# A change to a kernel

A Trainium2 kernel in raw Bass. Each change is traced through the code before it is run; then its result is given, and at the end why.

## The inputs

The reference program's inputs, by name, type and shape:

~~~text
L0_attn_x: float32 [1, 4096, 256]
L0_attn_W_in: float32 [1024, 256]
L0_attn_conv_w: float32 [512, 1, 4]
L0_attn_conv_b: float32 [512]
L0_attn_W_x: float32 [48, 512]
L0_attn_W_dt: float32 [512, 16]
L0_attn_b_dt: float32 [512]
L0_attn_A_log: float32 [512, 16]
L0_attn_D_param: float32 [512]
L0_attn_W_out: float32 [256, 512]
L0_ffn_base_W: float32 [256, 256]
L0_ffn_base_b: float32 [256]
L0_ffn_disc_mu: float32 [8, 256]
L0_ffn_disc_sigma: float32 [8, 256]
L0_ffn_down_W: float32 [8, 256, 64]
L0_ffn_down_b: float32 [8, 64]
L0_ffn_up_W: float32 [8, 64, 256]
L0_ffn_up_b: float32 [8, 256]
L0_ffn_conv_W: float32 [8, 256, 256]
L0_ffn_conv_b: float32 [8, 256]
L1_attn_W_Q: float32 [256, 256]
L1_attn_W_K: float32 [256, 256]
L1_attn_W_V: float32 [256, 256]
L1_attn_W_O: float32 [256, 256]
L1_ffn_centroids: float32 [8, 256]
L1_ffn_ln_g: float32 [8, 256]
L1_ffn_ln_b: float32 [8, 256]
L1_ffn_w1: float32 [8, 1024, 256]
L1_ffn_b1: float32 [8, 1024]
L1_ffn_w2: float32 [8, 256, 1024]
L1_ffn_b2: float32 [8, 256]
~~~

## The kernel

This version passes the check below. Parts that the changes do not touch are left out, as marked.

~~~python
from contextlib import ExitStack
import concourse.bass as bass
from concourse import mybir
F32 = mybir.dt.float32
BF16 = mybir.dt.bfloat16
I32 = mybir.dt.int32
U32 = mybir.dt.uint32
ALU = mybir.AluOpType
ACT = mybir.ActivationFunctionType
AXX = mybir.AxisListType.X
P = 128
L = 4096
DM = 256
# ... lines 14 to 20 left out
NC = L // TC
TT = L // P
# ... lines 23 to 25 left out
def prime(sp, sems):
    for sem in sems:
        sp.sem_inc(sem, PRIMED)
class Mem:
# ... lines 30 to 36 left out
    def sb(self, name, shape, dt=F32):
        return self.stack.enter_context(self.nc.sbuf_tensor(name, shape, dt))
    def ps(self, name, shape, dt=F32):
        return self.stack.enter_context(self.nc.psum_tensor(name, shape, dt))
    def sem(self, name):
        self.sems.append(self.stack.enter_context(self.nc.semaphore(name)))
        return self.sems[-1]
    def clear_sems(self):
        with self.nc.Block() as block:
            @block.gpsimd
            def _(pool):
                pool.sem_clear(range(self.sems[0].num, self.sems[-1].num + 1))
def mixer_front(nc, S, D, keep):
    bc_parts = keep["bc_parts"]
    with Mem(nc) as m:
        xT = m.sb("s1_xT", [P, KD, L])
# ... lines 53 to 86 left out
        with nc.Block() as block:
            @block.sync
            def _(sp):
# ... lines 90 to 96 left out
                sp.dma_start(xT[:, :, TC:L], x_from[:, :, TC:L]).then_inc(rest_loaded, 16)
                with sp.Fori(0, NC) as c:
                    for d in range(ND):
                        sp.wait_ge(z_ready, c * ND + (Z0 + d + 1))
                        sp.dma_start(D["sz"][d * P:(d + 1) * P, bass.ds(c * TC, TC)], sz[:, d, :]).then_inc(z_out[d], 16)
                        sp.wait_ge(u_ready, c * ND + (U0 + d + 1))
                        sp.dma_start(D["u"][d * P:(d + 1) * P, bass.ds(c * TC, TC)], u[:, d, :]).then_inc(u_out[d], 16)
                    for d in range(ND):
                        sp.wait_ge(delta_ready, PRIMED + c * ND + (d + 1))
                        sp.dma_start(D["delta"][d * P:(d + 1) * P, bass.ds(c * TC, TC)],
# ... lines 107 to 112 left out
            def _(pe):
                pe.wait_ge(loaded, 16 * LOADS)
                with pe.Fori(0, NC) as c:
                    for n in range(2 * ND):
# ... lines 117 to 120 left out
                        for k in range(KD):
                            mm = nc.tensor.matmul(p_proj[n % ND][:], w_in[:, k, n * P:(n + 1) * P],
                                                  xT[:, k, bass.ds(c * TC, TC)], start=k == 0, stop=k == KD - 1)
# ... lines 124 to 138 left out
            def _(act):
# ... lines 140 to 144 left out
                with act.Fori(0, NC) as c:
# ... lines 146 to 162 left out
                    nc.scalar.copy(bc_parts[0:2 * NS, bass.ds(c * TC, TC)], p_x[0:2 * NS, :]).then_inc(hi_ready, 1)
# ... lines 164 to 168 left out
                    nc.scalar.copy(bc_parts[2 * NS:4 * NS, bass.ds(c * TC, TC)], bc_mid[:])
# ... lines 170 to 182 left out
            def _(dve):
# ... lines 184 to 186 left out
                with dve.Fori(0, NC) as c:
# ... lines 188 to 199 left out
                    nc.vector.tensor_tensor(bc_rest[:], p_x[0:2 * NS, :], bc_parts[0:2 * NS, bass.ds(c * TC, TC)],
                                            ALU.subtract).then_inc(rest_ready, 1)
                    dve.wait_ge(mid_ready, c + 1)
                    nc.vector.tensor_tensor(bc_parts[4 * NS:6 * NS, bass.ds(c * TC, TC)], bc_rest[:], bc_mid[:],
# ... lines 204 to 220 left out
def set_identity(pool, tile, cleared, done):
    n = tile.shape[0]
# ... lines 223 to 225 left out
    nc_pool.affine_select(out=tile[:], in_=tile[:], compare_op=ALU.not_equal, fill=1.0, base=0,
                          pattern=[[-1, n]], channel_multiplier=1).then_inc(done, 1)
def mixer_scan(nc, S, D, keep):
# ... lines 229 to 231 left out
    Q = ND * NG
    RH, RA, RP = 4, 2, 4
    with Mem(nc) as m:
# ... lines 235 to 259 left out
        with nc.Block() as block:
            @block.sync
            def _(sp):
                prime(sp, yz_out)
                def load(c, d):
                    at = (slice(d * P, (d + 1) * P), bass.ds(c * TC, TC))
# ... lines 266 to 268 left out
                def store(c, d):
                    sp.dma_start(D["yz"][d * P:(d + 1) * P, bass.ds(c * TC, TC)], yz[:, d, :]).then_inc(yz_out[d], 16)
# ... lines 271 to 377 left out
            def _(pe):
                def spread(c, g):
                    for j in range(2 * GN):
# ... lines 381 to 383 left out
                        nc.tensor.matmul(p_rep[k % RP][:], sel[:, row, :], bc_parts[:, bass.ds(c * TC, TC)],
# ... lines 385 to 413 left out
class NormRing:
    N0 = FREE * JT
    def __init__(self, m, S, tag, of=None):
# ... lines 417 to 435 left out
    def wait_free(self, eng, c, n):
        eng.wait_ge(self.norm_ready, c * JT + (n + 1) * JT)
    def wait_normed(self, eng, c, n):
        eng.wait_ge(self.norm_ready, c * JT + (self.N0 + (n + 1) * JT))
# ... lines 440 to 458 left out
def mixer_out(nc, S, D, keep):
    xn, xt = keep["xn"], keep["xt"]
    with Mem(nc) as m:
# ... lines 462 to 471 left out
        with nc.Block() as block:
            @block.sync
            def _(sp):
                def load(c, n):
                    sp.dma_start(yz[n % 2][:], D["yz"].rearrange("(k p) n -> p k n", p=P)[
                        :, :, bass.ds((c + n) * TC, TC)]).then_inc(chunk_in[n % 2], 16)
                    sp.dma_start(xin[n % 2][:], D["x"][bass.ds((c + n) * TC, TC), :].rearrange(
                        "(j p) n -> p j n", p=P)).then_inc(chunk_in[n % 2], 16)
                sp.dma_start(w_out[:], D["w_out"].rearrange("(k p) n -> p k n", p=P)).then_inc(w_loaded, 16)
                load(0, 0)
                load(0, 1)
                with sp.Fori(0, NC - 3, 2) as c:
                    for n in (2, 3):
                        sp.wait_ge(R.sum_ready, c * JT + (PRIMED + (n - 1) * JT))
                        load(c, n)
            @block.gpsimd
            def _(pool):
                set_identity(pool, ident, cleared, ident_ready)
                pool.sem_inc(kept, FREE)
                with pool.Fori(0, NC - 1, 2) as c:
                    for n in range(2):
                        R.wait_normed(pool, c, n)
                        pool.tensor_copy(xn[:, bass.ds((c + n) * JT, JT), :], R.y[n][:]).then_inc(kept, 1)
# ... lines 495 to 518 left out
            def _(act):
                def take(c, n):
                    take_turned(act, c, n, xt, p_t, turned, turn_taken)
                act.sem_inc(turn_taken, 2)
                act.wait_ge(R.eps_ready, 1)
                R.scalar_std(act, 0, 0)
                with act.Fori(0, NC - 3, 2) as c:
                    R.scalar_std(act, c, 1)
                    take(c, 0)
                    R.scalar_std(act, c, 2)
                    take(c, 1)
                R.scalar_std(act, NC - 2, 1)
                take(NC - 2, 0)
                take(NC - 2, 1)
# ... lines 533 to 565 left out
def take_turned(act, c, n, xt, p_t, turned, turn_taken):
    for j in range(JT):
        act.wait_ge(turned, c * JT + (n * JT + j + 1))
        act.copy(xt[:, :, bass.ds((c * JT + (n * JT + j)) * P, P)],
# ... lines 570 to 572 left out
def adapter(nc, S, D, keep):
    xn, xt = keep["xn"], keep["xt"]
    with Mem(nc) as m:
# ... lines 576 to 604 left out
        with nc.Block() as block:
            @block.sync
            def _(sp):
                sp.dma_start(disc[:], D["disc"].rearrange("(k p) n -> p k n", p=P)).then_inc(w_loaded, 16)
                sp.dma_start(base[:], D["base"].rearrange("(k p) n -> p k n", p=P)).then_inc(w_loaded, 16)
                sp.dma_start(bias[R1:R1 + 1, 0, :], D["base_b"]).then_inc(w_loaded, 16)
                sp.wait_ge(chosen, 1)
                e = sp.value_load(choice[0:1, 0:1], min_val=0, max_val=E0 - 1)
                sp.dma_start(down[:], D["down"].rearrange("e (k p) n -> p (e k) n", p=P)[
                    :, bass.ds(e * KD, KD), :]).then_inc(e_loaded, 16)
                sp.dma_start(up[:], D["up"].rearrange("e (k p) n -> p (e k) n", p=P)[
                    :, bass.ds(e * KD, KD), :]).then_inc(e_loaded, 16)
                sp.dma_start(outm[:], D["outm"].rearrange("e (k p) n -> p (e k) n", p=P)[
                    :, bass.ds(e * KD, KD), :]).then_inc(e_loaded, 16)
                sp.dma_start(down_b[:], D["down_b"][bass.ds(e * R1, R1), :]).then_inc(e_loaded, 16)
                sp.dma_start(bias[R1:R1 + 1, 1, :], D["outm_b"][bass.ds(e, 1), :]).then_inc(e_loaded, 16)
            @block.gpsimd
            def _(pool):
                set_identity(pool, ident, cleared, ident_ready)
                pool.sem_inc(kept, FREE)
                def take_x(c, n):
                    pool.tensor_copy(xs[n % 2][:], xt[:, :, bass.ds((c + n) * TC, TC)]).then_inc(x_taken, 1)
                def keep_norm(c, n):
                    R.wait_normed(pool, c, n)
                    pool.tensor_copy(xn[:, bass.ds((c + n) * JT, JT), :], R.y[n][:]).then_inc(kept, 1)
                take_x(0, 0)
                take_x(0, 1)
                with pool.Fori(0, NC - 3, 2) as c:
                    for n in range(2):
                        pool.wait_ge(out_ready, c * JT + (n + 1) * JT)
                        take_x(c, n + 2)
                        keep_norm(c, n)
                keep_norm(NC - 2, 0)
                keep_norm(NC - 2, 1)
# ... lines 639 to 685 left out
            def _(act):
# ... lines 687 to 692 left out
                def take(c, n):
                    act.wait_ge(x_taken, c + (n + 1))
                    take_turned(act, c, n, xt, p_t, turned, turn_taken)
# ... lines 696 to 712 left out
            def _(dve):
# ... lines 714 to 717 left out
                for k in range(KD):
                    for c in range(NC):
                        st = nc.vector.bn_stats(bst[:, k, c, :], xt[:, k, c * TC:(c + 1) * TC])
                st.then_inc(step, 1)
                dve.wait_ge(step, 1)
                for k in range(KD):
                    st = nc.vector.bn_aggr(mv[:, k, :], bst[:, k, :, :].rearrange("p c s -> p (c s)"))
                st.then_inc(step, 1)
                dve.wait_ge(step, 2)
                dve.wait_ge(w_loaded, 48)
                for k in range(KD):
# ... lines 729 to 731 left out
                    st = nc.vector.tensor_tensor(iv[:, k, :], disc[:, k, E0:2 * E0], disc[:, k, E0:2 * E0], ALU.mult)
                st.then_inc(step, 1)
                dve.wait_ge(step, 3)
                nc.vector.reciprocal(iv[:], iv[:]).then_inc(step, 1)
                for k in range(KD):
                    st = nc.vector.scalar_tensor_tensor(out=t[:, k, :], in0=disc[:, k, 0:E0], scalar=vec[:, k, 0:1],
                                                        in1=disc[:, k, 0:E0], op0=ALU.add, op1=ALU.mult)
                st.then_inc(step, 1)
                dve.wait_ge(step, 5)
                for k in range(KD):
                    st = nc.vector.tensor_scalar(t[:, k, :], t[:, k, :], vec[:, k, 1:2], None, ALU.add)
                st.then_inc(step, 1)
# ... lines 744 to 759 left out
                def add(c, n):
                    if n:
                        R.wait_free(dve, c, n)
                    for j in range(JT):
                        dve.wait_ge(out_ready, c * JT + (n * JT + j + 1))
                        nc.vector.tensor_tensor(R.s[n % 2][:, j, :], p_o[j][:, 0:DM], xn[:, c * JT + (n * JT + j), :],
# ... lines 766 to 779 left out
NH = 16
DH = DM // NH
COMBOS = [(0, 0), (0, 1), (0, 2), (1, 0), (1, 1), (2, 0)]
SR = len(COMBOS) * DH
VW = 32
def qkv(nc, S, D, keep):
    xt, v_all = keep["xt"], keep["v_all"]
    with Mem(nc) as m:
# ... lines 788 to 799 left out
        with nc.Block() as block:
            @block.sync
            def _(sp):
                prime(sp, [v_mm, low_ready, *qk_out[0], *qk_out[1]])
                sp.dma_start(w_qk[:], D["w_qk"].rearrange("(k p) n -> p k n", p=P)).then_inc(w_loaded, 16)
                sp.dma_start(w_v[:], D["w_v"].rearrange("(k p) n -> p k n", p=P)).then_inc(w_loaded, 16)
                with sp.Fori(0, NC - 1, 2) as c:
                    for par in range(2):
                        for t in range(4):
                            sp.wait_ge(low_ready, PRIMED + c * 4 + (par * 4 + t + 1))
                            row = (t // 2) * 3 * DM + (t % 2) * P
                            sp.dma_start(D["qk"].rearrange("(a r) n -> r a n", r=DM)[
                                (t % 2) * P:(t % 2 + 1) * P, (t // 2) * 3:(t // 2) * 3 + 3,
                                bass.ds((c + par) * TC, TC)], parts[par][t][:]).then_inc(qk_out[par][t], 16)
                for par in range(2):
                    for t in range(4):
                        sp.wait_ge(qk_out[par][t], PRIMED + 16 * NC // 2)
            @block.gpsimd
            def _(pool):
                def take_x(c, n):
                    pool.tensor_copy(xs[n % 2][:], xt[:, :, bass.ds((c + n) * TC, TC)]).then_inc(x_taken, 1)
                def low_parts(c, n):
                    for t in range(4):
                        pool.wait_ge(mid_ready, c * 4 + (n * 4 + t + 1))
                        pool.tensor_tensor(parts[n][t][:, 2, :], rest[t][:], parts[n][t][:, 1, :],
                                           ALU.subtract).then_inc(low_ready, 1)
                take_x(0, 0)
                take_x(0, 1)
                with pool.Fori(0, NC - 3, 2) as c:
                    for n in range(2):
                        low_parts(c, n)
                        pool.wait_ge(v_mm, c * JT + (PRIMED + (n + 1) * JT))
                        pool.sem_inc(gate, 1)
                        take_x(c, n + 2)
                low_parts(NC - 2, 0)
                low_parts(NC - 2, 1)
            @block.tensor
            def _(pe):
                pe.wait_ge(w_loaded, 32)
                with pe.Fori(0, NC - 1, 2) as c:
                    for par in range(2):
                        pe.wait_ge(x_taken, c + (par + 1))
                        for t in range(4):
                            pe.wait_ge(rest_ready, c * 4 + (par * 4 + t + 1))
                            for k in range(KD):
                                mm = nc.tensor.matmul(p_qk[t][:], w_qk[:, k, t * P:(t + 1) * P], xs[par][:, k, :],
                                                      start=k == 0, stop=k == KD - 1)
                            mm.then_inc(qk_mm, 1)
                        for j in range(JT):
                            pe.wait_ge(v_taken, c * JT + (par * JT + j + 1))
                            for k in range(KD):
                                mm = nc.tensor.matmul(p_v[j % 2][:, 0:DM], xs[par][:, k, j * P:(j + 1) * P],
                                                      w_v[:, k, :], start=k == 0, stop=k == KD - 1)
                            mm.then_inc(v_mm, 1)
            @block.scalar
            def _(act):
                act.sem_inc(v_taken, 2)
                with act.Fori(0, NC - 1, 2) as c:
                    for par in range(2):
                        for t in range(4):
                            act.wait_ge(qk_mm, c * 4 + (par * 4 + t + 1))
                            act.wait_ge(qk_out[par][t], PRIMED + c * 8)
                            nc.scalar.copy(parts[par][t][:, 0, :], p_qk[t][:]).then_inc(hi_ready, 1)
                        for j in range(JT):
                            i = par * JT + j
                            act.wait_ge(rest_ready, c * 4 + (4 + i + 1))
                            nc.scalar.copy(parts[par][j][:, 1, :], rest[j][:]).then_inc(mid_ready, 1)
                            act.wait_ge(v_mm, PRIMED + c * JT + (i + 1))
                            nc.scalar.copy(v_all[:, :, c * JT + i, :],
                                           p_v[j % 2][:, 0:DM].rearrange("p (h d) -> p h d", h=NH)).then_inc(v_taken, 1)
            @block.vector
            def _(dve):
                dve.sem_inc(rest_ready, 4)
                with dve.Fori(0, NC - 1, 2) as c:
                    for par in range(2):
                        for t in range(4):
                            k = par * 4 + t
                            dve.wait_ge(hi_ready, c * 4 + (k + 1))
                            dve.wait_ge(low_ready, PRIMED + c * 4 + max(k - 3, 0))
                            nc.vector.tensor_tensor(rest[t][:], p_qk[t][:], parts[par][t][:, 0, :],
                                                    ALU.subtract).then_inc(rest_ready, 1)
def attention(nc, S, D, keep):
    v_all, att = keep["v_all"], keep["att"]
    NB = 3
    R1B, R2B, RPT = 3, 3, 8
    QUADS = [(Q, g) for Q in range(NC) for g in range(Q + 1)]
    LAST = {Q: max(b for b, x in enumerate(QUADS) if x[0] == Q) for Q in range(NC)}
    NQ = len(QUADS)
# ... lines 888 to 896 left out
    STACK_IN = 16 * 2 * len(COMBOS)
    def count(h, per, more=0):
        return h[0] * per + (h[1] * per + more)
    def turns(h, per):
        return h[0] * (per // NB) + (h[1] // NB + 1) * per
    def comb_of(b):
        return next((Q for Q in range(NC - 1) if LAST[Q] + 2 == b), None)
    with Mem(nc) as m:
        qs = [m.sb(f"s6_qs{i}", [P, L], BF16) for i in range(NB)]
        ks = [m.sb(f"s6_ks{i}", [P, L], BF16) for i in range(NB)]
        vh = [m.sb(f"s6_vh{i}", [P, TT, VW]) for i in range(NB)]
        pt = [m.sb(f"s6_pt{i}", [P, TC]) for i in range(RPT)]
        oT = [m.sb(f"s6_oT{i}", [P, TC]) for i in range(2)]
        rec = [m.sb(f"s6_rec{i}", [P, JT]) for i in range(2)]
        mx = m.sb("s6_mx", [P, TT, NC])
        negm = m.sb("s6_negm", [P, TT])
        m_rest = m.sb("s6_m_rest", [TT, P])
        m_parts = m.sb("s6_m_parts", [TT, 3, P], BF16)
        identb = m.sb("s6_identb", [P, P], BF16)
        ident = m.sb("s6_ident", [P, P])
        comb = m.sb("s6_comb", [P, VW])
        mask1 = m.sb("s6_mask1", [P, P], BF16)
        mask2 = m.sb("s6_mask2", [P, TC], BF16)
        p_1 = [m.ps(f"s6_p_1{i}", [P, TC]) for i in range(R1B)]
        p_2 = [m.ps(f"s6_p_2{i}", [P, TC]) for i in range(R2B)]
        p_oT = m.ps("s6_p_oT", [P, TC])
# ... lines 923 to 935 stand in the diff
                prime(sp, [pv_done, misc_mm])
                def send_maxima(h, buf):
                    sp.wait_ge(mp_ready, count(h, 1, 1))
# ... lines 939 to 944 stand in the diff
                        send_maxima((r, i), i % NB)
            @block.gpsimd
            def _(pool):
# ... lines 948 to 959 stand in the diff
                pool.wait_ge(const_step, 3)
                pool.affine_select(out=identb[:], in_=identb[:], compare_op=ALU.not_equal, fill=1.0, base=0,
                                   pattern=[[-1, P]], channel_multiplier=1).then_inc(const_step, 1)
                pool.memset(mask1[:], 0.0).then_inc(const_step, 1)
                pool.memset(mask2[:], NEG).then_inc(const_step, 1)
                pool.memset(comb[:], 0.0).then_inc(const_step, 1)
                pool.wait_ge(const_step, 7)
                pool.affine_select(out=mask1[:], in_=mask1[:], compare_op=ALU.is_ge, fill=NEG, base=0,
                                   pattern=[[-1, P]], channel_multiplier=1).then_inc(const_step, 1)
                pool.affine_select(out=mask2[:, TC - P:], in_=mask2[:, TC - P:], compare_op=ALU.is_gt, fill=0.0,
                                   base=0, pattern=[[-1, P]], channel_multiplier=1).then_inc(const_step, 1)
                for j in range(P // VW):
# ... lines 972 to 977 stand in the diff
                    for i in range(NB):
                        load(n + i, i, True)
                load(NH - 1, (NH - 1) % NB, True)
            @block.tensor
            def _(pe):
                def first_pass(h, buf, x):
                    i, kc = TILES1[x]
                    last = kc == i // 4
                    w = (i % 4 + 1) * P if last else TC
                    pe.wait_ge(s1_taken, count(h, S1, x + 1))
                    mm = nc.tensor.matmul(p_1[x % R1B][:, 0:w], qs[buf][0:SR, i * P:(i + 1) * P],
                                          ks[buf][0:SR, kc * TC:kc * TC + w], start=True, stop=not last)
                    if last:
                        mm = nc.tensor.matmul(p_1[x % R1B][:, w - P:w], identb[:], mask1[:], start=False, stop=True)
                    mm.then_inc(s1_mm, 1)
                def second_pass(h, buf, b, x):
# ... lines 994 to 999 left out
                    mm = nc.tensor.matmul(p[:, off:TC], ks[buf][0:SR + 3, t * P:(t + 1) * P],
                                          qs[buf][0:SR + 3, Q * TC + off:(Q + 1) * TC], start=True, stop=t < 4 * Q)
# ... lines 1002 to 1006 left out
                def values(h, buf, b):
# ... lines 1008 to 1010 left out
                    for x in range(4):
                        t, k = 4 * g + x, 4 * b + x
                        off = (t - 4 * Q) * P if Q and t > 4 * Q else 0
                        pe.wait_ge(exp_ready, count(h, 4 * NQ, R2B + k + 1))
                        mm = nc.tensor.matmul(p_oT[x * VW:(x + 1) * VW, off:TC], vh[buf][:, t, :],
                                              pt[k % RPT][:, off:TC], start=g == 0, stop=g == Q)
                    mm.then_inc(pv_done, 1)
                def combine(h, Q, use):
                    pe.wait_ge(oT_taken, count(h, NC, Q + 2))
                    pe.wait_ge(misc_taken, count(h, MISC, use))
                    for j in range(JT):
                        mm = nc.tensor.matmul(p_c[:, j, 0:DH + 1], oT[Q % 2][:, j * P:(j + 1) * P],
                                              comb[:, 0:DH + 1], start=True, stop=True)
                    mm.then_inc(misc_mm, 1)
                def turn_maxima(h, use):
                    pe.wait_ge(s1_taken, count(h, S1, R1B + S1))
                    pe.wait_ge(misc_taken, use)
                    nc.tensor.transpose(p_mT, negm[:], ident[:]).then_inc(misc_mm, 1)
                def head(h, ahead):
                    after, buf, nxt = (h[0], h[1] + 1), h[1], (h[1] + 1) % NB
# ... lines 1031 to 1044 stand in the diff
                        if comb_of(b) is not None:
                            combine(h, comb_of(b), use)
                            use += 1
                        if b == TURN_AT and ahead:
                            turn_maxima(after, count(h, MISC, use))
# ... lines 1050 to 1061 stand in the diff
                head((NH - 1, 0), False)
            @block.scalar
            def _(act):
                def head(h):
                    for b, (Q, g) in enumerate(QUADS):
                        for x in range(4):
                            k = 4 * b + x
                            off = (4 * g + x - 4 * Q) * P if Q and g == Q else 0
                            act.wait_ge(s2_mm, count(h, 4 * NQ, k + 1))
                            if x == 0:
                                act.wait_ge(pv_done, PRIMED + count(h, NQ, max(b - 1, 0)))
                            nc.scalar.activation(pt[k % RPT][:, off:TC], p_2[k % R2B][:, off:TC], ACT.Exp,
                                                 scale=DH ** -0.5).then_inc(exp_ready, 1)
                        done = Q - 1 if g == 0 and Q else (NC - 1 if b == NQ - 1 else None)
                        if done is not None:
                            act.wait_ge(pv_done, PRIMED + count(h, NQ, LAST[done] + 1))
                            act.wait_ge(misc_mm, PRIMED + count(h, MISC, done))
                            nc.scalar.copy(oT[done % 2][:], p_oT[:]).then_inc(oT_taken, 1)
# ... lines 1080 to 1084 left out
            def _(dve):
# ... lines 1086 to 1103 left out
                def divide(h, Q, use):
                    dve.wait_ge(misc_mm, PRIMED + count(h, MISC, use + 1))
                    dve.wait_ge(misc_taken, count(h, MISC, use))
                    nc.vector.reciprocal(rec[Q % 2][:], p_c[:, :, DH]).then_inc(rec_ready, 1)
                    dve.wait_ge(rec_ready, count(h, NC, Q + 1))
                    nc.vector.tensor_tensor(att[:, Q * JT:(Q + 1) * JT, bass.ds(count(h, DH), DH)], p_c[:, :, 0:DH],
                                            rec[Q % 2][:].unsqueeze(2).to_broadcast([P, JT, DH]),
                                            ALU.mult).then_inc(misc_taken, 1)
                def head(h, ahead):
                    after, x1, use = (h[0], h[1] + 1), 0, 1
                    for b in range(NQ):
                        for _ in range(share[b] if ahead else 0):
                            row_max(after, x1)
                            x1 += 1
                        if b == NQ - SLOW - 1 and ahead:
                            negate(after)
                        if comb_of(b) is not None:
                            divide(h, comb_of(b), use)
                            use += 1
                        if b == TURN_AT and ahead:
                            dve.wait_ge(m_in[h[1]], turns(h, MAX_IN))
                            split_maxima(after, count(h, MISC, use))
# ... lines 1126 to 1139 stand in the diff
                split_maxima((0, 0), 0)
                with dve.Fori(0, NH - NB, NB) as r:
                    for i in range(NB):
                        head((r, i), True)
                head((NH - 1, 0), False)
E1 = 8
DF = 1024
KF = DF // P
BLOCKS = TT + E1 - 1
def attention_out(nc, S, D, keep):
    xn, att, aff = keep["xn"], keep["att"], keep["aff"]
    with Mem(nc) as m:
        w_o = m.sb("s7_w_o", [P, KD, DM])
        cent = m.sb("s7_cent", [P, KD, E1])
        zeros = m.sb("s7_zeros", [P, DM])
        ident = m.sb("s7_ident", [P, P])
# ... lines 1156 to 1170 left out
        with nc.Block() as block:
            @block.sync
            def _(sp):
                prime(sp, [yT_ready, x3T_ready, aff_taken])
                sp.dma_start(w_o[:], D["w_o"].rearrange("(k p) n -> p k n", p=P)).then_inc(w_loaded, 16)
                sp.dma_start(cent[:], D["cent"].rearrange("(k p) n -> p k n", p=P)).then_inc(w_loaded, 16)
                sp.wait_ge(zeros_ready, 1)
                sp.dma_start(D["sorted_in"].rearrange("(b p) n -> p b n", p=P),
                             zeros[:].unsqueeze(1).to_broadcast([P, BLOCKS, DM])).then_inc(zero_out, 16)
                for e in range(E1):
                    sp.dma_start(keep["w1"][:, e * KD:(e + 1) * KD, :],
                                 D["w1"][e].rearrange("(k p) n -> p k n", p=P)).then_inc(keep["w1_in"], 16)
                sp.wait_ge(zero_out, 16)
            @block.gpsimd
            def _(pool):
# ... lines 1186 to 1189 left out
                def take_att(c, n):
                    pool.tensor_copy(ya[n % 2][:], att[:, bass.ds((c + n) * JT, JT), :]).then_inc(att_taken, 1)
                def keep_x3(c, n):
                    at = bass.ds((c + n) * JT, JT)
                    R.wait_normed(pool, c, n)
                    pool.tensor_tensor(xn[:, at, :], R.y[n][:], R.y[n][:], ALU.add).then_inc(kept, 1)
                def keep_input(c, n):
                    at = bass.ds((c + n) * JT, JT)
# ... lines 1198 to 1200 left out
                    pool.tensor_copy(att[:, at, :], R2.y[n][:]).then_inc(kept2, 1)
# ... lines 1202 to 1268 left out
            def _(act):
# ... lines 1270 to 1281 left out
                def take_affinity(c, n):
                    act.wait_ge(aff_mm, c + (n + 1))
                    nc.scalar.copy(aff[:, bass.ds((c + n) * JT, JT), :], p_a[:]).then_inc(aff_taken, 1)
# ... lines 1285 to 1302 left out
            def _(dve):
                def add(c, n):
                    if n:
                        R.wait_free(dve, c, n)
                    for i in range(JT // 2):
                        dve.wait_ge(out_ready, c * 2 + (2 * n + i + 1))
                        nc.vector.tensor_tensor(R.s[n % 2][:, 2 * i:2 * i + 2, :], p_o[i][:],
                                                xn[:, bass.ds(c * JT + (n * JT + 2 * i), 2), :],
# ... lines 1311 to 1335 left out
def route(nc, S, D, keep):
    att, aff, alpha, slot, expert_of = (keep[n] for n in ("att", "aff", "alpha", "slot", "expert_of"))
    with Mem(nc) as m:
        top = m.sb("s8_top", [P, TT])
# ... lines 1340 to 1350 left out
        before = m.sb("s8_before", [P, E1, TT])
# ... lines 1352 to 1364 left out
        consts, tri_step, onehot_ready, rank_mm = S("consts"), S("tri_step"), S("onehot_ready"), S("rank_mm")
# ... lines 1366 to 1368 left out
        with nc.Block() as block:
            @block.sync
            def _(sp):
                for e in range(E1):
                    sp.dma_start(keep["w2"][:, e * KF:(e + 1) * KF, :],
                                 D["w2"][e].rearrange("(k p) n -> p k n", p=P)).then_inc(keep["w2_in"], 16)
            @block.gpsimd
            def _(pool):
                for e in range(E1):
                    pool.memset(order[:, :, e:e + 1], float(E1 - e)).then_inc(consts, 1)
                pool.iota(steps[:, 0, :], pattern=[[1, BLOCKS]], base=0, channel_multiplier=0,
                          allow_small_or_imprecise_dtypes=True).then_inc(consts, 1)
                pool.iota(starts[:, 0, :], pattern=[[P, TT]], base=0, channel_multiplier=0,
                          allow_small_or_imprecise_dtypes=True).then_inc(consts, 1)
                pool.memset(ones[:], 1.0).then_inc(consts, 1)
                pool.memset(ones8[:], 1.0).then_inc(consts, 1)
# ... lines 1385 to 1387 left out
                pool.memset(carry[:, :, 0:1], 0.0).then_inc(consts, 1)
                pool.affine_select(out=triangle[:], in_=triangle[:], compare_op=ALU.is_gt, fill=0.0, base=0,
                                   pattern=[[1, P]], channel_multiplier=-1).then_inc(consts, 1)
                pool.wait_ge(slots_ready, 1)
                for t in range(TT):
                    pool.indirect_dma_start(D["sorted_in"][:], bass.IndirectOffsetOnAxis(ap=slot[:, t:t + 1], axis=0),
                                            att[:, t, :], None).then_inc(scattered, 16)
                pool.wait_ge(scattered, 16 * TT)
            @block.tensor
            def _(pe):
                pe.wait_ge(consts, NCONST)
                pe.wait_ge(onehot_ready, 1)
                nc.tensor.matmul(p_rank[:], triangle[:], onehot_b[:], start=True, stop=True)
                nc.tensor.matmul(p_count[:], ones[:], onehot_b[:], start=True, stop=True).then_inc(rank_mm, 1)
            @block.scalar
            def _(act):
                act.wait_ge(top_ready, 1)
                nc.scalar.activation(ex[:], top[:], ACT.Exp, scale=-1.0).then_inc(exp_ready, 1)
            @block.vector
            def _(dve):
                dve.wait_ge(consts, NCONST)
                nc.vector.tensor_reduce(top[:], aff[:], AXX, ALU.max).then_inc(top_ready, 1)
                dve.wait_ge(top_ready, 1)
                nc.vector.tensor_tensor(hit[:], aff[:], top[:].unsqueeze(2).to_broadcast([P, TT, E1]),
# ... lines 1412 to 1465 left out
def experts(nc, S, D, keep):
# ... lines 1467 to 1469 left out
    with Mem(nc) as m:
# ... lines 1471 to 1474 left out
        area = keep["att"][:].rearrange("p (n k) d -> p n (k d)", k=KF // KD)
# ... lines 1476 to 1492 left out
        def expert(eng, q, i):
            return eng.value_load(expert_of[0:1, bass.ds(q * N3 + i, 1)], min_val=0, max_val=E1 - 1)
        with nc.Block() as block:
            @block.sync
            def _(sp):
                prime(sp, [*hT_ready, y_ready, *y_out])
                def load(q, i):
                    sp.dma_start(xb[i % N3][:], D["sorted_in"][bass.ds(q * (N3 * P) + i * P, P), :]
                                 ).then_inc(x_in[i % N3], 16)
                def store(q, i):
                    sp.wait_ge(y_ready, PRIMED + n(q, i, 1, 1))
                    sp.dma_start(D["sorted_out"][bass.ds(q * (N3 * P) + i * P, P), :], y[i][:]).then_inc(y_out[i], 16)
# ... lines 1505 to 1519 left out
            def _(pool):
                set_identity(pool, ident, cleared, ident_ready)
# ... lines 1522 to 1577 left out
            def _(act):
                def take_hidden(q, i):
                    act.wait_ge(h_mm, n(q, i, 2, 1))
                    nc.scalar.copy(h[i % N3][:, 0:TC], p_h[0][:]).then_inc(h_taken[0], 1)
                def block_step(q, i, last):
                    if not last or i + 1 < N3:
                        take_hidden(q, i + 1)
                    e = expert(act, q, i)
                    act.wait_ge(h_turned, n(q, i, 2, 1))
                    for k in range(KF // 2):
                        rl = nc.scalar.activation(hT[i][:, k, :], p_t[0][:, k, :], ACT.Relu,
                                                  bias=b1[:, bass.ds(e * KF + k, 1)])
                    rl.then_inc(hT_ready[0], 1)
                act.wait_ge(vec_in, 48)
                take_hidden(0, 0)
                with act.Fori(0, TURNS - 1) as q:
                    for i in range(N3):
                        block_step(q, i, False)
                for i in range(N3):
                    block_step(TURNS - 1, i, True)
            @block.vector
            def _(dve):
# ... lines 1600 to 1609 left out
                def block_step(q, i, last):
# ... lines 1611 to 1614 left out
                    for k in range(KF // 2):
                        rl = nc.vector.tensor_scalar(hT[i][:, KF // 2 + k, :], p_t[1][:, k, :],
                                                     b1[:, bass.ds(e * KF + KF // 2 + k, 1)], 0.0, ALU.add, ALU.max)
# ... lines 1618 to 1632 left out
def finish(nc, S, D, keep):
    xn, alpha, slot = keep["xn"], keep["alpha"], keep["slot"]
    with Mem(nc) as m:
# ... lines 1636 to 1639 left out
        with nc.Block() as block:
            @block.sync
            def _(sp):
                prime(sp, [*out_done])
                with sp.Fori(0, NC - 1, 2) as c:
                    for par in range(2):
                        R.wait_normed(sp, c, par)
                        sp.dma_start(D["out"][0, bass.ds((c + par) * TC, TC), :].rearrange("(j p) n -> p j n", p=P),
                                     R.y[par][:]).then_inc(out_done[par], 16)
                for par in range(2):
                    sp.wait_ge(out_done[par], PRIMED + 16 * NC // 2)
            @block.gpsimd
            def _(pool):
                for t in range(TT):
                    par = t // JT % 2
                    if t >= 2 * JT:
                        pool.wait_ge(R.sum_ready, PRIMED + t - 2 * JT + 1)
                    pool.indirect_dma_start(f[par][:, t % JT, :], None, D["sorted_out"][:],
                                            bass.IndirectOffsetOnAxis(ap=slot[:, t:t + 1], axis=0)
                                            ).then_inc(gathered[par], 16)
            @block.scalar
            def _(act):
                act.wait_ge(R.eps_ready, 1)
                with act.Fori(0, NC - 1, 2) as c:
                    R.scalar_std(act, c, 0)
                    R.scalar_std(act, c, 1)
            @block.vector
            def _(dve):
                def add(c, n):
# ... lines 1669 to 1671 left out
                    for j in range(JT):
                        t = c * JT + (n * JT + j)
                        nc.vector.scalar_tensor_tensor(
                            out=R.s[n % 2][:, j, :], in0=f[n % 2][:, j, :], scalar=alpha[:, bass.ds(t, 1)],
                            in1=xn[:, t, :], op0=ALU.mult, op1=ALU.add).then_inc(R.sum_ready, 1)
                    R.vector_stats(dve, c, n)
                def norm(c, n):
                    dve.wait_ge(out_done[n], PRIMED + c * 8)
                    R.vector_norm(dve, c, n)
                R.vector_setup(dve)
                add(0, 0)
                with dve.Fori(0, NC - 3, 2) as c:
                    add(c, 1)
                    norm(c, 0)
                    add(c, 2)
                    norm(c, 1)
                add(NC - 2, 1)
                norm(NC - 2, 0)
                norm(NC - 2, 1)
SCRATCH = {
    "sz": ((DI, L), F32), "u": ((DI, L), F32), "delta": ((DI, L), F32), "yz": ((DI, L), F32),
# ... lines 1693 to 1703 stand in the diff
            keep["bc_parts"] = m.sb("bc_parts", [3 * 2 * NS, L], BF16)
# ... lines 1705 to 1713 stand in the diff
        keep["slot"] = top.sb("slot", [P, TT], U32)
        keep["expert_of"] = top.sb("expert_of", [1, BLOCKS], I32)
        keep["w1_in"], keep["w2_in"] = top.sem("w1_in"), top.sem("w2_in")
        with Mem(nc) as ex:
            keep["att"] = ex.sb("att", [P, TT, DM])
            with Mem(nc) as v:
                keep["v_all"] = v.sb("v_all", [P, NH, TT, DH])
                with Mem(nc) as m:
                    keep["xt"] = m.sb("xt", [P, KD, L])
# ... lines 1723 to 1733 stand in the diff
            with Mem(nc) as st:
                experts(nc, st.sem, D, keep)
        with Mem(nc) as st:
            finish(nc, st.sem, D, keep)
def lay_out(x):
    import numpy as np
    def T(a):
        return np.ascontiguousarray(a.T)
    X = x["L0_attn_x"][0]
    w_x = x["L0_attn_W_x"]
    a = {
        "xT": T(X), "x": np.ascontiguousarray(X),
        "w_in": T(x["L0_attn_W_in"]),
        "w_x": T(np.concatenate([w_x[RK:], w_x[:RK]])),
        "w_dt": T(x["L0_attn_W_dt"]),
        "mixer_vecs": np.concatenate([x["L0_attn_conv_w"][:, 0, :], x["L0_attn_conv_b"][:, None],
# ... lines 1750 to 1765 left out
def kernel(**inputs):
# ... lines 1767 to 1771 left out
    D = {n: nc.dram_tensor(f"in_{n}", a.shape, mybir.dt.from_np(a.dtype), kind="ExternalInput").ap()
         for n, a in arrays.items()}
    out = nc.dram_tensor("out", (1, L, DM), F32, kind="ExternalOutput").ap()
    build(nc, D, out)
    r = _run(nc, [{f"in_{n}": a for n, a in arrays.items()}], core_ids=[0])
    return r.results[0]["out"]
~~~

## The check

Each version is built for the chip and then run in the instruction-level simulator with its race detector on. The run must end, and the outputs must be finite and agree with the reference within bounds. A version can fail by a data race, a semaphore race, a deadlock, NaN or inf, wrong values, a read of memory that it has not written, or a refusal by the build. The simulator fills memory that was never written with NaN and refuses most reads of bytes that still belong to an earlier tile.

## Change 1, to the kernel above

~~~diff
--- before.py
+++ after.py
@@ -923,13 +923,19 @@
         p_misc = m.ps("s6_p_misc", [P, TC])
         p_c = p_misc[:, 0:JT * VW].rearrange("p (j d) -> p j d", j=JT)
         p_mT = p_misc[0:TT, JT * VW:JT * VW + P]
-        const_step, consts, buf_set = S("const_step"), S("consts"), S("buf_set")
+        const_step, consts, buf_set, first_in = S("const_step"), S("consts"), S("buf_set"), S("first_in")
         stack_in = [S(f"stack_in{i}") for i in range(NB)]
         m_in = [S(f"m_in{i}") for i in range(NB)]
         v_ready, s1_mm, s1_taken = S("v_ready"), S("s1_mm"), S("s1_taken")
         misc_mm, misc_taken, mstep, mp_ready = S("misc_mm"), S("misc_taken"), S("mstep"), S("mp_ready")
         s2_mm, exp_ready, pv_done, oT_taken, rec_ready = (
             S("s2_mm"), S("exp_ready"), S("pv_done"), S("oT_taken"), S("rec_ready"))
+        def load_stacks(eng, n, buf, done):
+            for x, (qp, kp) in enumerate(COMBOS):
+                eng.dma_start(qs[buf][x * DH:(x + 1) * DH, :],
+                              D["qk"][bass.ds(n * DH + qp * DM, DH), :]).then_inc(done, 16)
+                eng.dma_start(ks[buf][x * DH:(x + 1) * DH, :],
+                              D["qk"][bass.ds(n * DH + (3 + kp) * DM, DH), :]).then_inc(done, 16)
         with nc.Block() as block:
             @block.sync
             def _(sp):
@@ -939,6 +945,7 @@
                     for part in range(3):
                         sp.dma_start(qs[buf][SR + part:SR + part + 1, :].rearrange("o (i p) -> o i p", p=P),
                                      m_parts[:, part, :]).then_inc(m_in[buf], 16)
+                load_stacks(sp, 0, 0, first_in)
                 send_maxima((0, 0), 0)
                 with sp.Fori(0, NH - NB, NB) as r:
                     for i in range(1, NB + 1):
@@ -948,12 +955,9 @@
                 def load(n, buf, behind):
                     if behind:
                         pool.wait_ge(pv_done, PRIMED + (n - (NB - 1)) * NQ)
-                    pool.wait_ge(buf_set, 1)
-                    for x, (qp, kp) in enumerate(COMBOS):
-                        pool.dma_start(qs[buf][x * DH:(x + 1) * DH, :],
-                                       D["qk"][bass.ds(n * DH + qp * DM, DH), :]).then_inc(stack_in[buf], 16)
-                        pool.dma_start(ks[buf][x * DH:(x + 1) * DH, :],
-                                       D["qk"][bass.ds(n * DH + (3 + kp) * DM, DH), :]).then_inc(stack_in[buf], 16)
+                    if behind or n:
+                        load_stacks(pool, n, buf, stack_in[buf])
+                    pool.wait_ge(buf_set, 3 * NB)
                     pool.tensor_copy(vh[buf][:, :, 0:DH], v_all[:, n, :, :]).then_inc(v_ready, 1)
                 set_identity(pool, ident, const_step, const_step)
                 pool.memset(identb[:], 0.0).then_inc(const_step, 1)
@@ -972,6 +976,15 @@
                     pool.wait_ge(const_step, 9 + j)
                     pool.affine_select(out=comb[:], in_=comb[:], compare_op=ALU.not_equal, fill=1.0, base=-VW * j,
                                        pattern=[[-1, VW]], channel_multiplier=1).then_inc(const_step, 1)
+                pool.wait_ge(const_step, 9 + P // VW)
+                for i in range(NB):
+                    pool.memset(vh[i][:], 0.0).then_inc(buf_set, 1)
+                for i in range(NB):
+                    pool.wait_ge(buf_set, NB + i)
+                    pool.memset(ks[i][SR:SR + 3, :], 1.0).then_inc(buf_set, 1)
+                pool.wait_ge(buf_set, 2 * NB)
+                for i in range(NB):
+                    pool.memset(vh[i][:, :, DH:DH + 1], 1.0).then_inc(buf_set, 1)
                 for n in range(NB):
                     load(n, n, False)
                 with pool.Fori(NB, NH - NB, NB) as n:
@@ -1031,14 +1044,14 @@
                     pe.wait_ge(m_in[buf], turns(h, MAX_IN))
                     pe.wait_ge(v_ready, count(h, 1, 1))
                     if ahead:
-                        pe.wait_ge(stack_in[nxt], turns(after, STACK_IN))
+                        pe.wait_ge(stack_in[nxt], turns(after, STACK_IN) - (0 if nxt else STACK_IN))
                     x1, use = 0, 1
                     for b in range(NQ):
                         n1 = share[b] if ahead else 0
                         for x in range(4):
                             if x == 3 and b:
                                 values(h, buf, b - 1)
-                            for _ in range(n1 // 4 + (x < n1 % 4)):
+                            for _ in range(n1 // 4 + (x >= 4 - n1 % 4)):
                                 first_pass(after, nxt, x1)
                                 x1 += 1
                             second_pass(h, buf, b, x)
@@ -1050,12 +1063,12 @@
                             use += 1
                     values(h, buf, NQ - 1)
                     combine(h, NC - 1, use)
-                pe.wait_ge(buf_set, 1)
                 pe.wait_ge(const_step, 9 + P // VW)
-                pe.wait_ge(stack_in[0], STACK_IN)
+                pe.wait_ge(first_in, STACK_IN)
                 for x in range(N1):
                     first_pass((0, 0), 0, x)
                 turn_maxima((0, 0), 0)
+                pe.wait_ge(buf_set, 3 * NB)
                 with pe.Fori(0, NH - NB, NB) as r:
                     for i in range(NB):
                         head((r, i), True)
@@ -1126,14 +1139,8 @@
                             use += 1
                     divide(h, NC - 1, use)
                 dve.sem_inc(s1_taken, R1B)
-                for i in range(NB):
-                    nc.vector.memset(vh[i][:], 0.0).then_inc(consts, 1)
-                    nc.vector.memset(ks[i][SR:SR + 3, :], 1.0).then_inc(consts, 1)
                 nc.vector.memset(mx[:], NEG).then_inc(consts, 1)
-                dve.wait_ge(consts, 2 * NB + 1)
-                for i in range(NB):
-                    st = nc.vector.memset(vh[i][:, :, DH:DH + 1], 1.0)
-                st.then_inc(buf_set, 1)
+                dve.wait_ge(consts, 1)
                 for x in range(N1):
                     row_max((0, 0), x)
                 negate((0, 0))
@@ -1693,11 +1700,26 @@
     "qk": ((2 * 3 * DM, L), BF16),
     "sorted_in": ((BLOCKS * P, DM), F32), "sorted_out": ((BLOCKS * P, DM), F32),
 }
-def build(nc, D, out):
+def dump(nc, top, D, keep, debug):
+    done = top.sem("dumped")
+    k = "xt" if "xt_o" in debug else "xn"
+    D["xn_o"] = nc.dram_tensor("xn_o", (L, DM), F32, kind="ExternalOutput").ap()
+    D["xt_o"] = nc.dram_tensor("xt_o", (DM, L), F32, kind="ExternalOutput").ap()
+    with nc.Block() as block:
+        @block.sync
+        def _(sp):
+            if "xn_o" in debug:
+                sp.dma_start(D["xn_o"].rearrange("(j p) n -> p j n", p=P), keep["xn"][:]).then_inc(done, 16)
+            if "xt_o" in debug:
+                sp.dma_start(D["xt_o"].rearrange("(k p) n -> p k n", p=P), keep["xt"][:]).then_inc(done, 16)
+            sp.wait_ge(done, 16 * len(set(debug) & {"xn_o", "xt_o"}))
+def build(nc, D, out, debug=(), stop=99):
     D = dict(D)
     D["out"] = out
     for name, (shape, dt) in SCRATCH.items():
-        D[name] = nc.dram_tensor(name, shape, dt, kind="Internal").ap()
+        D[name] = nc.dram_tensor(name, shape, dt, kind="ExternalOutput" if name in debug else "Internal").ap()
+    if "bcdbg" in debug:
+        D["bcdbg"] = nc.dram_tensor("bcdbg", (96, L), BF16, kind="ExternalOutput").ap()
     with Mem(nc) as top:
         keep = {}
         with Mem(nc) as m:
@@ -1705,9 +1727,13 @@
             with Mem(nc) as st:
                 mixer_front(nc, st.sem, D, keep)
                 st.clear_sems()
+            if stop == 1:
+                return
             with Mem(nc) as st:
                 mixer_scan(nc, st.sem, D, keep)
                 st.clear_sems()
+        if stop == 2:
+            return
         keep["xn"] = top.sb("xn", [P, TT, DM])
         keep["aff"] = top.sb("aff", [P, TT, E1])
         keep["alpha"] = top.sb("alpha", [P, TT])
@@ -1723,11 +1749,18 @@
                     for n, stage in ((3, mixer_out), (4, adapter), (5, qkv)):
                         with Mem(nc) as st:
                             stage(nc, st.sem, D, keep)
+                        if stop == n:
+                            return dump(nc, top, D, keep, debug)
                 with Mem(nc) as st:
                     attention(nc, st.sem, D, keep)
+            if stop == 6:
+                keep["xn"] = keep["att"]
+                return dump(nc, top, D, keep, debug)
             keep["w1"] = ex.sb("w1", [P, E1 * KD, DF])
             with Mem(nc) as st:
                 attention_out(nc, st.sem, D, keep)
+            if stop == 7:
+                return dump(nc, top, D, keep, debug)
             keep["w2"] = ex.sb("w2", [P, E1 * KF, DM])
             with Mem(nc) as st:
                 route(nc, st.sem, D, keep)
~~~

### Trace

1. Hunks, in order.
   - Attention adds semaphore `first_in` and the helper `load_stacks`, which writes rows 0..95 of `qs[buf]` and `ks[buf]`.
   - SP issues `load_stacks(sp, 0, 0, first_in)` before the first `send_maxima`.
   - Pool's `load` skips the stacks for head 0, and its `buf_set` wait becomes `3 * NB` and moves below the DMAs.
   - Pool takes over the memsets of `vh`, the `ks` ones rows and the `vh` ones column.
   - PE changes its `stack_in[nxt]` threshold and the order of first passes, waits on `first_in`, and waits on `buf_set` later.
   - DVE loses those memsets and waits `consts` at 1.
   - `build` gains `debug` and `stop`, with `dump` and early returns.

2. Helper and SP load. `SR` = 6 * 16 = 96, and x = 0..5 covers rows 0..95 of `qs[0]` and `ks[0]`. There are 12 DMAs at 16 each, so `first_in` reaches 192 = `STACK_IN`. PE waits `first_in` at 192, the full total, so partial DMA increments cannot satisfy it. Operands are plain HWDGE copies, BF16 to BF16, with no cast, which the Trainium skill allows from SP. The source `D["qk"]` was stored in `qkv`, whose SP stream ends with waits for every `qk_out` at `PRIMED + 16 * NC // 2`, and that is ahead of this DMA on the same SP stream.

3. Could SP's load meet another writer of buffer 0? `send_maxima` writes `qs[buf][SR + part...]`, rows 96..98, which are disjoint. Pool's `ks[i][SR:SR + 3, :]` is also rows 96..98. The next stack load into buffer 0 is `load(3, 0, True)`, which first waits `pv_done` at `PRIMED + (3 - 2) * NQ`: all of head 0's values. PE reaches those increments only after its `first_in` wait. The chain SP DMA, PE, Pool DMA is complete.

4. Pool's `load`. `if behind or n` with n a loop register short-circuits on `behind`. With ints, n = 0 skips; n = 1 and n = 2 load 192 each onto `stack_in[1]` and `stack_in[2]`. Those DMAs now precede the wait on `buf_set`, but they write rows 0..95 only, so the memset of rows 96..98 is not involved. `tensor_copy(vh[buf][:, :, 0:DH], ...)` does overlap the zeroing of `vh`; it follows `pool.wait_ge(buf_set, 3 * NB)` = 9.

5. Pool constants. Taking `set_identity` as two increments, which agrees with `pool.wait_ge(const_step, 3)` after the `identb` memset, the count runs 4 after its select, 5, 6, 7 after the three memsets, 9 after the mask selects, and 13 after four `comb` selects. The added `pool.wait_ge(const_step, 9 + P // VW)` is 13, so it is met.
   - `buf_set`: three `vh` memsets give 1..3. The `ks` memsets wait 3, 4, 5 and give 4..6. The wait at 6 precedes the ones columns, giving 7..9.
   - The ones column overlaps its earlier zeroing; the wait at 6 needs every earlier memset to have finished. All nine increments come from Pool, and each overlapping pair has a full-count wait between.
   - All targets are SBUF, which GpSimd may write; the start partition is 96.

6. Does any reader outrun the moved memsets? First passes read `qs[buf][0:SR]`, `ks[buf][0:SR]`, `identb` and `mask1`. The last two are covered by PE's `const_step` wait at 13, so the removed `buf_set` wait protected nothing they use. Second passes read `ks[0:SR + 3]` and lie inside `head`, after `pe.wait_ge(buf_set, 3 * NB)`. The `vh` reads follow `v_ready`, whose first increment comes from a copy behind 9. The maxima rows still follow `m_in[buf]`.

7. The threshold `turns(after, STACK_IN) - (0 if nxt else STACK_IN)`.
   - r = 0, i = 0: nxt = 1, 192, met by `load(1)`.
   - r = 0, i = 2: nxt = 0, 2 * 192 - 192 = 192, met by `load(3)`, now the first load on `stack_in[0]`.
   - Middle, r = 6, i = 2: 6 * 64 + 384 - 192 = 576 = 3 * 192, from heads 3, 6 and 9.
   - Last, r = 12, i = 2: 768 + 192 = 960 = 5 * 192, from heads 3, 6, 9, 12 and 15.
   - For nxt = 1 at r = 12: 768 + 192 = 960, from heads 1, 4, 7, 10 and 13.
   Could a later load fill an earlier wait? `load(6)` waits for the values of heads up to 3, which PE issues after the head 3 stack wait. Subtracting a constant from a register expression already occurs in `n - (NB - 1)`.

8. The first-pass order. For remainder 1 the extra pass moves from x = 0 to x = 3; for 2, to x = 2, 3; for 3, to x = 1, 2, 3; for 0, `x >= 4` adds none. Each b still issues `n1` passes, with x1 ascending, so the `p_1` ring and DVE's order stay matched.

9. Can the later placement deadlock? At x = 3, `values(b - 1)` now precedes more first passes. It needs the exps of b - 1, which need second passes already issued and, at x = 0, `pv_done` through b - 3 completed blocks or fewer. None of these printed waits names a row maximum of the next head. DVE at b takes `share[b]` maxima before `divide`; PE issues those passes before `combine`. DVE held in `divide` for an earlier b waits for a combine earlier in PE's stream. The three-slot ring needs only row maximum x - 3. No cycle appears. Lines 994-999 and 1080-1084 are left out.

10. PSUM. `p_1`, `p_2`, `p_oT` and `p_misc` are 3 + 3 + 1 + 1 full 2 KiB banks, so moving a `start=True` first pass next to an open `p_oT` group clears bits in another bank only.

11. DVE. Only `mx` raises `consts` now, and the wait is 1 before `row_max`. DVE no longer touches `vh` or `ks`. At startup PE and DVE alternate through the `p_1` ring without needing Pool beyond `const_step` 13, and Pool does not wait on either before `load(3)`.

12. `build`. The visible call is `build(nc, D, out)`, so `debug` is empty and `stop` is 99: scratch stays `Internal`, no stop value (1 to 7) equals 99, and `dump` is never entered. One extra semaphore is allocated; the total cannot be formed from printed lines.

13. Weighing. No fault was found. The riskiest access is PE's read of `ks` rows 96..98, now filled by Pool; `pe.wait_ge(buf_set, 3 * NB)` before the head loop closes it. Next is buffer 0's shifted count, closed by 192 at head 3 and 960 at head 15. The forecast is a pass, with the residue in left-out lines.

Verdict before the run: it passes the check (chance of passing: 90 in 100).

### Result

The version passed the check.

## Why change 1 passed

A near version failed with a data race:

~~~text
RaceCondition: Serialization hazard (Pool instruction with Q7 core 6 writing SBUF partitions 96-111 then Pool instruction with Q7 core 0 writing SBUF partitions 96-111): the earlier instruction is Pool instruction #381 and engine Pool is only synchronized with Pool instructions through #379 when the current instruction issues; two Q7 cores both reading, or both writing, the same 16 SBUF partitions at the same time can corrupt data and hang the Pool engine (seen on trn2 hardware). Make the Pool engine wait for the earlier instruction's completion before it issues the current one.
Earlier instruction:
[cut]
~~~

From that version to this one (the hunks that bear on the fault; 6 others are left out):

~~~diff
--- before.py
+++ after.py
@@ -977,6 +977,9 @@
                     pool.affine_select(out=comb[:], in_=comb[:], compare_op=ALU.not_equal, fill=1.0, base=-VW * j,
                                        pattern=[[-1, VW]], channel_multiplier=1).then_inc(const_step, 1)
+                pool.wait_ge(const_step, 9 + P // VW)
                 for i in range(NB):
                     pool.memset(vh[i][:], 0.0).then_inc(buf_set, 1)
+                for i in range(NB):
+                    pool.wait_ge(buf_set, NB + i)
                     pool.memset(ks[i][SR:SR + 3, :], 1.0).then_inc(buf_set, 1)
                 pool.wait_ge(buf_set, 2 * NB)
~~~

The easiest break is the move of the memsets from the Vector engine to Pool. `vh[i][:]` starts at partition 0, so core 6 serves 96-111; `ks[i][SR:SR + 3, :]` starts at 96, so core 0 serves that group. Rule, from the message: two Q7 cores must not both read, or both write, the same 16 partitions at once, even on different bytes.

The near version issued each `vh[i]` memset and then its `ks[i]` memset with no wait between. Its message, "core 6 writing SBUF partitions 96-111 then ... core 0", fits that pair, likely `vh[0]` then `ks[0]`; the report is cut before naming it. The same hazard with the cores reversed, core 0 then core 6, would recur unguarded from `ks[0]` to `vh[1]`.

The passing version splits the loops. `pool.wait_ge(buf_set, NB + i)` holds `ks[0]` until 3, when all `vh` memsets are done, and the later ones until 4 and 5. `pool.wait_ge(buf_set, 2 * NB)` then holds the column memsets, again core 6, until the three `ks` memsets finish. `pool.wait_ge(const_step, 9 + P // VW)` at 13 also settles the `comb` selects first.

The trace in hindsight. The forecast was right. Step 5 decided it by reciting the waits 3, 4, 5 and 6, but reasoned only from overlapping bytes ("each overlapping pair has a full-count wait between"). It noted "the start partition is 96" without drawing the change of core from it, so the real risk was closed by the right lines for an incomplete reason, and step 13 ranked another access as riskiest. One count is off: in step 9 the exps of block b - 1 wait for `max(b - 2, 0)` completed blocks, blocks 0 to b - 3, not for "b - 3 completed blocks or fewer"; PE has by then issued `values` through b - 2, so the conclusion stands. Step 4's order holds only inside one call: the wait in `load(0, 0, False)` at 9 comes before the stack DMAs of heads 1 and 2. Recounted: 192 for `first_in`; 13 for `const_step`; 9 for `buf_set`; 192, 576 and 960 for `stack_in[0]`. Step 5's two increments in `set_identity`, step 9's waits and step 10's bank size (`TC`) rest on left-out lines. The pass settles the deadlock and space doubts for the simulator and build; a chip run is not run.

To carry over. When work moves to Pool, compare the start partitions of neighbouring Pool operands: if both are read, or both are written, and the starts map one group of 16 partitions to different Q7 cores, look for a completion wait or an explicit drain between them even where no byte overlaps.
